# A change to a kernel

A Trainium2 kernel in Tile for eight cores. Each change is traced through the code before it is run; then its result is given, and at the end why.

## The inputs

From the reference program:

~~~python
kernel_name = 'mk_flamingo_gated_d1_seqx_r4_7cbdac'
~~~

The reference program's inputs, by name, type and shape, before any split over the cores:

~~~text
x: bfloat16 [4, 512, 256]
ctx_512: bfloat16 [4, 512, 128]
g_xattn: bfloat16 [1]
g_ffn: bfloat16 [1]
L0_xattn_Wk: bfloat16 [256, 256]
L0_xattn_bk: bfloat16 [256]
L0_xattn_Wq: bfloat16 [256, 256]
L0_xattn_bq: bfloat16 [256]
L0_xattn_Wv: bfloat16 [256, 256]
L0_xattn_bv: bfloat16 [256]
L0_xattn_Wck: bfloat16 [128, 256]
L0_xattn_bck: bfloat16 [256]
L0_xattn_Wcq: bfloat16 [256, 256]
L0_xattn_bcq: bfloat16 [256]
L0_xattn_Wcv: bfloat16 [128, 256]
L0_xattn_bcv: bfloat16 [256]
L0_xattn_Wp: bfloat16 [256, 256]
L0_xattn_bp: bfloat16 [256]
L0_ffn_router_w: bfloat16 [8, 256]
L0_ffn_w1: bfloat16 [8, 256, 512]
L0_ffn_w2: bfloat16 [8, 512, 256]
~~~

## The kernel

This version passes the check below. Lines that stand in the diff are not repeated here, as marked.

~~~python
import numpy as np
import concourse.bass as bass
import concourse.tile as tile
from concourse import mybir
from concourse.kernels.custom_comms.mesh import tile_mesh_allgather_device
F32 = mybir.dt.float32
BF16 = mybir.dt.bfloat16
U32 = mybir.dt.uint32
ACTF = mybir.ActivationFunctionType
ALU = mybir.AluOpType
GROUPS = [list(range(8))]
def input_shard_spec():
    b = ("core_a", "core_b")
    return {"x": (b, None, None), "ctx_512": (b, None, None)}
def _consts():
    m = np.zeros((2, 128, 64), np.float32)
    for p in range(2):
        k = np.arange(128)[:, None]
        i = np.arange(64)[None, :]
        m[p] = (k <= 2 * i + p).astype(np.float32)
    m = np.concatenate([m, m], axis=2)
    ev = np.zeros((128, 2), np.float32)
    r = np.arange(128)
# ... lines 24 to 40 stand in the diff
    from contextlib import ExitStack
# ... lines 42 to 252 stand in the diff
        st2 = T([128, 2, 6], F32, "st2")
        mv2 = T([128, 2, 2], F32, "mv2")
# ... lines 255 to 351 stand in the diff
~~~

## The check

Each version is built for the chip and then run in the instruction-level simulator with its race detector on. The run must end, and the outputs must be finite and agree with the reference within bounds. A version can fail by a data race, a semaphore race, a deadlock, NaN or inf, wrong values, a read of memory that it has not written, or a refusal by the build. The simulator fills memory that was never written with NaN and refuses most reads of bytes that still belong to an earlier tile. Tile gives a tile its slot at its first write; tiles of one tag take their slots in the order in which the code first writes them, while other ready work may be reordered; a deadlock over slots is found when the kernel is built.

## Change 1, to the kernel above

~~~diff
--- before.py
+++ after.py
@@ -24,17 +24,16 @@
     ev[:, 0] = ((r // 16) % 2 == 0)
     ev[:, 1] = ((r // 16) % 2 == 1)
     io = np.tile(np.arange(8, dtype=np.float32)[None], (128, 1))
-    misc = np.concatenate([ev, io], axis=1)
-    return m, misc, np.eye(128, dtype=np.float32)
+    misc = np.concatenate([ev, io, np.eye(128, dtype=np.float32)], axis=1)
+    return m, misc
 def kernel(tc, ins, outs):
     nc = tc.nc
     out = outs[0]
     pid = nc.partition_id()
     par = pid % 2
-    mask_np, misc_np, eye_np = _consts()
+    mask_np, misc_np = _consts()
     mask_d = nc.inline_tensor(mask_np)
     misc_d = nc.inline_tensor(misc_np)
-    eye_d = nc.inline_tensor(eye_np)
     x, ctx = ins["x"], ins["ctx_512"]
     W = {k[len("L0_xattn_"):]: v for k, v in ins.items() if k.startswith("L0_xattn_")}
     rw, w1, w2 = ins["L0_ffn_router_w"], ins["L0_ffn_w1"], ins["L0_ffn_w2"]
@@ -42,211 +41,195 @@
     with ExitStack() as es:
         cst = es.enter_context(tc.tile_pool(name="cst", bufs=1))
         wk = es.enter_context(tc.tile_pool(name="wk", bufs=2))
-        psS = es.enter_context(tc.tile_pool(name="psS", bufs=2, space=bass.MemoryType.PSUM))
-        psA = es.enter_context(tc.tile_pool(name="psA", bufs=2, space=bass.MemoryType.PSUM))
-        psM = es.enter_context(tc.tile_pool(name="psM", bufs=2, space=bass.MemoryType.PSUM))
+        psS = es.enter_context(tc.tile_pool(name="psS", bufs=3, space=bass.MemoryType.PSUM))
+        psA = es.enter_context(tc.tile_pool(name="psA", bufs=1, space=bass.MemoryType.PSUM))
+        psM = es.enter_context(tc.tile_pool(name="psM", bufs=1, space=bass.MemoryType.PSUM))
         def T(shape, dt, name):
             return cst.tile(shape, dt, name=name)
+        def WT(shape, dt, tag, bufs=2):
+            return wk.tile(shape, dt, tag=tag, name=tag, bufs=bufs)
+        def PS():
+            return psS.tile([128, 2, 512], F32, tag="s", name="s")
+        def PM(shape, dt):
+            return psM.tile(shape, dt, tag="m", name="m")
+        def PA():
+            return psA.tile([128, 512], F32, tag="a", name="a")
         xs = T([128, 4, 256], BF16, "xs")
         xv = x[0].rearrange("(t p) c -> p t c", p=128)
+        misc = T([128, 138], F32, "misc")
+        cs = T([128, 4, 128], BF16, "cs")
         nc.sync.dma_start(xs[:, 0:2, :], xv[:, 0:2, :])
-        nc.scalar.dma_start(xs[:, 2:4, :], xv[:, 2:4, :])
-        cs = T([128, 4, 128], BF16, "cs")
+        nc.scalar.dma_start(misc[:], misc_d[:, :])
         nc.sync.dma_start(cs[:], ctx[0].rearrange("(t p) c -> p t c", p=128))
-        eyef = T([128, 128], F32, "eyef")
-        nc.scalar.dma_start(eyef[:], eye_d[:, :])
-        misc = T([128, 10], F32, "misc")
-        nc.gpsimd.dma_start(misc[:], misc_d[:, :])
-        wt = {}
+        eyef = misc[:, 10:138]
+        wt, bt = {}, {}
         def loadw(n, eng):
             kk = W[n].shape[0] // 128
             t = T([128, kk, 256], BF16, "w_" + n)
             eng.dma_start(t[:], W[n].rearrange("(k p) o -> p k o", p=128))
             wt[n] = t
-        loadw("Wck", nc.sync)
+        def loadb(n, eng):
+            t = T([128, 2], BF16, "b_" + n)
+            eng.dma_start(t[:], W[n].rearrange("(c p) -> p c", p=128))
+            bt[n] = t
+        neghalf = T([128, 4], F32, "neghalf")
+        nc.gpsimd.memset(neghalf[:], -0.5)
+        loadb("bcq", nc.gpsimd)
+        loadb("bck", nc.gpsimd)
+        loadw("Wck", nc.scalar)
         loadw("Wcq", nc.scalar)
+        nc.sync.dma_start(xs[:, 2:4, :], xv[:, 2:4, :])
         loadw("Wcv", nc.sync)
-        loadw("Wk", nc.scalar)
+        loadw("Wk", nc.sync)
         loadw("Wq", nc.sync)
         loadw("Wv", nc.sync)
         loadw("Wp", nc.sync)
-        bt = {}
-        for n in ("bcq", "bck", "bq", "bk", "bv", "bcv"):
-            t = T([128, 2], BF16, "b_" + n)
-            nc.gpsimd.dma_start(t[:], W[n].rearrange("(c p) -> p c", p=128))
-            bt[n] = t
-        mask = T([128, 1, 128], BF16, "mask")
-        nc.gpsimd.dma_start(mask[:], mask_d[bass.ds(par, 1), :, :].rearrange("o p f -> p o f"))
-        gx = T([128, 2], BF16, "gx")
-        nc.gpsimd.dma_start(gx[:, 0:1], ins["g_xattn"][None, :].broadcast_to([128, 1]))
-        nc.gpsimd.dma_start(gx[:, 1:2], ins["g_ffn"][None, :].broadcast_to([128, 1]))
-        bpb = T([128, 256], BF16, "bpb")
-        nc.gpsimd.dma_start(bpb[:], W["bp"][None, :].broadcast_to([128, 256]))
-        rws = T([8, 256], BF16, "rws")
-        nc.gpsimd.dma_start(rws[:], rw[:, :])
         xq = T([128, 2, 256], BF16, "xq")
         xqv = x[0].rearrange("(t i two) c -> i t two c", t=2, two=2)
-        nc.gpsimd.dma_start(xq[:], xqv[:, :, bass.ds(par, 1), :].rearrange("i t o c -> i t (o c)"))
         w1s, w2s = [], []
         for e in range(8):
             a = T([128, 2, 512], BF16, f"w1_{e}")
             nc.sync.dma_start(a[:], w1[e].rearrange("(k p) f -> p k f", p=128))
+            w1s.append(a)
+        for e in range(8):
             b = T([128, 4, 256], BF16, f"w2_{e}")
             nc.sync.dma_start(b[:], w2[e].rearrange("(k p) f -> p k f", p=128))
-            w1s.append(a)
             w2s.append(b)
         eyeb = T([128, 128], BF16, "eyeb")
-        nc.vector.tensor_copy(eyeb[:], eyef[:])
-        neghalf = T([128, 4], F32, "neghalf")
-        nc.gpsimd.memset(neghalf[:], -0.5)
-        tg = T([128, 2], F32, "tg")
-        nc.scalar.activation(tg[:], gx[:], ACTF.Tanh)
-        va = {}
-        for n in ("v", "cv"):
-            va[n] = T([128, 4, 16, 17], BF16, "va_" + n)
-            nc.gpsimd.memset(va[n][:, :, :, 16:17], 1.0)
-        ps0 = [T([128, 4, 256], BF16, f"p0_{i}") for i in range(2)]
-        ps1 = [T([128, 2, 512], BF16, f"p1_{i}") for i in range(2)]
-        for t in ps0 + ps1:
-            nc.gpsimd.memset(t[:, :, 0:64], 0.0)
-        pcs = [T([128, 2, 512], BF16, f"pc_{i}") for i in range(2)]
-        bvs = T([128, 2], F32, "bvs")
-        nc.gpsimd.tensor_tensor(bvs[:], bt["bv"][:], bt["bcv"][:], ALU.add)
+        nc.vector.tensor_copy(eyeb[:], eyef)
         st = T([128, 4, 6], F32, "st")
         mv = T([128, 4, 2], F32, "mv")
         rs = T([128, 4], F32, "rs")
         rst = T([128, 4], F32, "rst")
         xn = T([128, 4, 256], BF16, "xn")
         xnT = T([128, 2, 512], BF16, "xnT")
-        for h in range(2):
+        def ln1_stats(h):
             for t in (2 * h, 2 * h + 1):
                 nc.vector.bn_stats(st[:, t, :], xs[:, t, :])
                 nc.vector.bn_aggr(mv[:, t, :], st[:, t, :])
             sl = slice(2 * h, 2 * h + 2)
             nc.vector.tensor_scalar(rs[:, sl], mv[:, sl, 1], 1e-5, None, ALU.add)
             nc.gpsimd.tensor_tensor(rst[:, sl], rs[:, sl], neghalf[:, sl], ALU.pow)
+        def ln1_apply(h):
             for t in (2 * h, 2 * h + 1):
                 nc.vector.tensor_scalar(xn[:, t, :], xs[:, t, :], mv[:, t, 0:1], rst[:, t:t + 1],
                                         ALU.subtract, ALU.mult)
-            pt = psM.tile([128, 2, 256], BF16, tag="m")
+        def ln1_T(h, pt):
             for k in range(2):
                 for t in range(2):
                     nc.tensor.transpose(pt[:, k, t * 128:(t + 1) * 128],
                                         xn[:, 2 * h + t, k * 128:(k + 1) * 128], eyeb[:])
-            nc.vector.tensor_copy(xnT[:, :, h * 256:(h + 1) * 256], pt[:])
-        cT = T([128, 512], BF16, "cT")
-        pt = psA.tile([128, 512], BF16, tag="a")
-        for t in range(4):
-            nc.tensor.transpose(pt[:, t * 128:(t + 1) * 128], cs[:, t, :], eyeb[:])
-        nc.scalar.copy(cT[:], pt[:])
+            nc.vector.tensor_copy(xnT[:, :, h * 256:(h + 1) * 256], pt)
         xnq = xnT.rearrange("c k (i two) -> c k i two", two=2)
-        def proj_k(n, src, kk, bias, dst):
-            for c in range(2):
-                pk = psS.tile([128, 1024], F32, tag="s")
-                for k in range(kk):
-                    rhs = src[:, k, :] if kk == 2 else src[:, :]
-                    nc.tensor.matmul(pk[:, 0:512], lhsT=wt[n][:, k, c * 128:(c + 1) * 128], rhs=rhs,
-                                     start=(k == 0), stop=(k == kk - 1))
-                nc.scalar.activation(dst[:, c, :], pk[:, 0:512], ACTF.Identity, bias=bias[:, c:c + 1])
-        def proj_q(n, bias, dst):
-            for c in range(2):
-                pq = psM.tile([128, 256], F32, tag="m")
-                for k in range(2):
-                    nc.tensor.matmul(pq[:], lhsT=wt[n][:, k, c * 128:(c + 1) * 128],
-                                     rhs=xnq[:, k, :, bass.ds(par, 1)],
-                                     start=(k == 0), stop=(k == 1))
-                for eo in range(2):
-                    nc.vector.tensor_scalar(dst[:, c, eo, :], pq[:], bias[:, c:c + 1],
-                                            misc[:, eo:eo + 1], ALU.add, ALU.mult)
-        def proj_v(n, src, kk, dst):
-            for t in range(4):
-                pv = psM.tile([128, 256], F32, tag="m")
-                for k in range(kk):
-                    lhs = src[:, k, t * 128:(t + 1) * 128] if kk == 2 else src[:, t * 128:(t + 1) * 128]
-                    nc.tensor.matmul(pv[:], lhsT=lhs, rhs=wt[n][:, k, :], start=(k == 0), stop=(k == kk - 1))
-                nc.vector.tensor_copy(dst[:, t, :, 0:16], pv.rearrange("p (h d) -> p h d", d=16))
-        bf = {}
-        for n in ("bcq", "bck", "bq", "bk"):
-            bf[n] = T([128, 2], F32, "bf_" + n)
-            nc.vector.tensor_copy(bf[n][:], bt[n][:])
         kcT = T([128, 2, 512], BF16, "kcT")
         kT = T([128, 2, 512], BF16, "kT")
         qcm = T([128, 2, 2, 256], BF16, "qcm")
         qm = T([128, 2, 2, 256], BF16, "qm")
-        proj_k("Wck", cT, 1, bf["bck"], kcT)
-        proj_q("Wcq", bf["bcq"], qcm)
-        proj_v("Wcv", cT, 1, va["cv"])
-        proj_k("Wk", xnT, 2, bf["bk"], kT)
-        proj_q("Wq", bf["bq"], qm)
-        proj_v("Wv", xnT, 2, va["v"])
-        xres = T([128, 2, 256], F32, "xres")
-        bps = T([128, 256], F32, "bps")
-        nc.vector.tensor_scalar(bps[:], bpb[:], tg[:, 0:1], None, ALU.mult)
-        for t in range(2):
-            nc.vector.tensor_tensor(xres[:, t, :], xq[:, t, :], bps[:], ALU.add)
-        rwT = T([128, 2, 8], F32, "rwT")
-        prw = psA.tile([128, 2, 8], BF16, tag="a")
-        for k in range(2):
-            nc.tensor.transpose(prw[:, k, :], rws[:, k * 128:(k + 1) * 128], eyeb[0:8, 0:8])
-        nc.vector.tensor_copy(rwT[:], prw[:])
-        cnt = {"n": 0}
-        def S_mm(out_ap, ksrc, qsrc, h, blk, q0, qn):
-            c, hh = divmod(h, 8)
-            s, eo = divmod(hh, 2)
-            nc.tensor.matmul(out_ap, lhsT=ksrc[32 * s:32 * s + 32, c, blk * 128:(blk + 1) * 128],
-                             rhs=qsrc[32 * s:32 * s + 32, c, eo, q0:q0 + qn], start=True, stop=True)
-        def PV_mm(acc, h, P_ap, vsrc, blk, first, last):
-            nc.tensor.matmul(acc[:, h * 17:h * 17 + 17], lhsT=P_ap, rhs=vsrc[:, blk, h, :],
-                             start=first, stop=last)
-        def cross_unit(t, u, acc):
+        va = {}
+        def proj_k(n, src, kk, bias, dst, c, pk, ev):
+            for k in range(kk):
+                rhs = src[:, k, :] if kk == 2 else src[:, :]
+                nc.tensor.matmul(pk, lhsT=wt[n][:, k, c * 128:(c + 1) * 128], rhs=rhs,
+                                 start=(k == 0), stop=(k == kk - 1))
+            if ev == "a":
+                nc.scalar.activation(dst[:, c, :], pk, ACTF.Identity, bias=bias[:, c:c + 1])
+            else:
+                nc.vector.tensor_scalar(dst[:, c, :], pk, bias[:, c:c + 1], None, ALU.add)
+        def proj_q(n, bias, dst, c, q0, qn, pq):
+            for k in range(2):
+                nc.tensor.matmul(pq, lhsT=wt[n][:, k, c * 128:(c + 1) * 128],
+                                 rhs=xnq[:, k, q0:q0 + qn, bass.ds(par, 1)],
+                                 start=(k == 0), stop=(k == 1))
+            for eo in range(2):
+                nc.vector.tensor_scalar(dst[:, c, eo, q0:q0 + qn], pq, bias[:, c:c + 1],
+                                        misc[:, eo:eo + 1], ALU.add, ALU.mult)
+        def proj_v(n, src, kk, dst, t, pv):
+            for k in range(kk):
+                lhs = src[:, k, t * 128:(t + 1) * 128] if kk == 2 else src[:, t * 128:(t + 1) * 128]
+                nc.tensor.matmul(pv, lhsT=lhs, rhs=wt[n][:, k, :], start=(k == 0), stop=(k == kk - 1))
+            nc.vector.tensor_copy(dst[:, t, :, 0:16], pv.rearrange("p (h d) -> p h d", d=16))
+        bf = {}
+        for n in ("bcq", "bck", "bq", "bk"):
+            bf[n] = T([128, 2], F32, "bf_" + n)
+        cT = T([128, 512], BF16, "cT")
+        ps0 = [T([128, 4, 256], BF16, f"p0_{i}") for i in range(3)]
+        ps1 = [T([128, 2, 512], BF16, f"p1_{i}") for i in range(3)]
+        pcs = [T([128, 2, 512], BF16, f"pc_{i}") for i in range(3)]
+        mask = T([128, 1, 128], BF16, "mask")
+        class Unit:
+            pass
+        def heads2(u):
             c, i = divmod(u, 4)
-            ha = 8 * c + [0, 1, 4, 5][i]
-            hb = ha + 2
-            s = psS.tile([128, 2, 512], F32, tag="s")
-            for j in range(4):
-                for b, h in enumerate((ha, hb)):
-                    S_mm(s[:, b, j * 128:(j + 1) * 128], kcT, qcm, h, j, t * 128, 128)
-            P = pcs[u % 2]
-            nc.scalar.activation(P[:], s[:], ACTF.Exp, scale=0.25)
-            for b, h in enumerate((ha, hb)):
-                for j in range(4):
-                    PV_mm(acc, h, P[:, b, j * 128:(j + 1) * 128], va["cv"], j, j == 0, j == 3)
-        def self0_unit(u, acc):
-            c, i = divmod(u, 2)
-            heads = [8 * c + 4 * i + d for d in range(4)]
-            s = psS.tile([128, 2, 512], F32, tag="s")
+            ha = 8 * c + (0, 4, 1, 5)[i]
+            return ha, ha + 2
+        def mk(kind, t, u):
+            U = Unit()
+            U.kind, U.t, U.u = kind, t, u
+            if kind == "c":
+                U.heads = heads2(u)
+                U.ksrc, U.qsrc, U.v = kcT, qcm, "cv"
+                U.blocks = [(j, j * 128, t * 128, 128, j * 128) for j in range(4)]
+                U.P = pcs[u % 3]
+            elif t == 0:
+                U.heads = tuple(4 * u + d for d in range(4))
+                U.ksrc, U.qsrc, U.v = kT, qm, "v"
+                U.blocks = [(1, 0, 64, 64, 0), (0, 64, 0, 128, 128)]
+                U.P = ps0[u % 3]
+            else:
+                U.heads = heads2(u)
+                U.ksrc, U.qsrc, U.v = kT, qm, "v"
+                U.blocks = [(3, 0, 192, 64, 0), (2, 64, 128, 128, 128), (0, 192, 128, 128, 256),
+                            (1, 320, 128, 128, 384)]
+                U.P = ps1[u % 3]
+            return U
+        def S_ops(U):
+            U.s = PS()
+            nh = len(U.heads)
+            res = []
             for b in range(2):
-                for d in range(2):
-                    h = heads[2 * b + d]
-                    S_mm(s[:, b, d * 256:d * 256 + 64], kT, qm, h, 1, 64, 64)
-                    S_mm(s[:, b, d * 256 + 64:d * 256 + 192], kT, qm, h, 0, 0, 128)
-            P = ps0[u % 2]
-            nc.scalar.activation(P[:, :, 64:256],
-                                 s.rearrange("p b (d f) -> p (b d) f", f=256)[:, :, 0:192],
-                                 ACTF.Exp, scale=0.25)
-            nc.vector.tensor_tensor(P[:, :, 64:192], P[:, :, 64:192],
-                                    mask[:].broadcast_to([128, 4, 128]), ALU.mult)
-            for k, h in enumerate(heads):
-                PV_mm(acc, h, P[:, k, 0:128], va["v"], 1, True, False)
-                PV_mm(acc, h, P[:, k, 128:256], va["v"], 0, False, True)
-        def self1_unit(u, acc):
-            c, i = divmod(u, 4)
-            ha = 8 * c + [0, 1, 4, 5][i]
-            hb = ha + 2
-            s = psS.tile([128, 2, 512], F32, tag="s")
-            for j, (o, q0, qn) in ((3, (0, 192, 64)), (2, (64, 128, 128)), (0, (192, 128, 128)), (1, (320, 128, 128))):
-                for b, h in enumerate((ha, hb)):
-                    S_mm(s[:, b, o:o + qn], kT, qm, h, j, q0, qn)
-            P = ps1[u % 2]
-            nc.scalar.activation(P[:, :, 64:512], s[:, :, 0:448], ACTF.Exp, scale=0.25)
-            nc.vector.tensor_tensor(P[:, :, 64:192], P[:, :, 64:192],
-                                    mask[:].broadcast_to([128, 2, 128]), ALU.mult)
-            for b, h in enumerate((ha, hb)):
-                for n, j in enumerate((3, 2, 0, 1)):
-                    PV_mm(acc, h, P[:, b, n * 128:(n + 1) * 128], va["v"], j, n == 0, n == 3)
+                ops = []
+                hs = U.heads[b:b + 1] if nh == 2 else U.heads[2 * b:2 * b + 2]
+                for d, h in enumerate(hs):
+                    c, hh = divmod(h, 8)
+                    s, eo = divmod(hh, 2)
+                    for (j, o, q0, qn, _) in U.blocks:
+                        base = o + d * 256
+                        ops.append((U.s[:, b, base:base + qn],
+                                    U.ksrc[32 * s:32 * s + 32, c, j * 128:(j + 1) * 128],
+                                    U.qsrc[32 * s:32 * s + 32, c, eo, q0:q0 + qn]))
+                res.append(ops)
+            return res
+        def S_emit(us):
+            lists = []
+            for U in us:
+                lists += S_ops(U)
+            n = max(len(l) for l in lists)
+            for i in range(n):
+                for l in lists:
+                    if i < len(l):
+                        nc.tensor.matmul(l[i][0], lhsT=l[i][1], rhs=l[i][2], start=True, stop=True)
+        def E_emit(U):
+            if U.kind == "c":
+                nc.scalar.activation(U.P[:], U.s[:], ACTF.Exp, scale=0.25)
+            elif U.t == 0:
+                nc.scalar.activation(U.P[:, :, 64:256],
+                                     U.s.rearrange("p b (d f) -> p (b d) f", f=256)[:, :, 0:192],
+                                     ACTF.Exp, scale=0.25)
+                nc.vector.tensor_tensor(U.P[:, :, 64:192], U.P[:, :, 64:192],
+                                        mask[:].broadcast_to([128, 4, 128]), ALU.mult)
+            else:
+                nc.scalar.activation(U.P[:, :, 64:512], U.s[:, :, 0:448], ACTF.Exp, scale=0.25)
+                nc.vector.tensor_tensor(U.P[:, :, 64:192], U.P[:, :, 64:192],
+                                        mask[:].broadcast_to([128, 2, 128]), ALU.mult)
+        def PV_emit(U, acc):
+            for d, h in enumerate(U.heads):
+                n = len(U.blocks)
+                for i, (j, _, _, _, po) in enumerate(U.blocks):
+                    nc.tensor.matmul(acc[:, h * 17:h * 17 + 17], lhsT=U.P[:, d, po:po + 128],
+                                     rhs=va[U.v][:, j, h, :], start=(i == 0), stop=(i == n - 1))
         def norm(acc, dst):
             av = acc[:, 0:272].rearrange("p (h d) -> p h d", d=17)
-            r = wk.tile([128, 16, 1], F32, tag="rden")
+            r = WT([128, 16, 1], F32, "rden")
             nc.vector.reciprocal(r[:], av[:, :, 16:17])
             nc.vector.tensor_tensor(dst.rearrange("p (h d) -> p h d", d=16), av[:, :, 0:16],
                                     r[:].broadcast_to([128, 16, 16]), ALU.mult)
@@ -255,97 +238,260 @@
         x1 = T([128, 2, 256], F32, "x1")
         gates = T([128, 2, 8], F32, "gates")
         x2T = T([128, 2, 2, 128], BF16, "x2T")
-        def attn(t):
-            accc = psA.tile([128, 512], F32, tag="a")
-            yc = wk.tile([128, 256], BF16, tag="yc")
-            for u in range(8):
-                cross_unit(t, u, accc)
-            norm(accc, yc[:])
-            accs = psA.tile([128, 512], F32, tag="a")
-            if t == 0:
-                for u in range(4):
-                    self0_unit(u, accs)
-            else:
-                for u in range(8):
-                    self1_unit(u, accs)
-            ysf = wk.tile([128, 256], BF16, tag="ysf")
-            norm(accs, ysf[:])
-            y = wk.tile([128, 256], BF16, tag="y")
-            nc.vector.tensor_tensor(y[:], ysf[:], yc[:], ALU.add)
-            return y
-        def mid(t, y):
-            py = psM.tile([128, 2, 128], BF16, tag="m")
-            yT = wk.tile([128, 2, 128], BF16, tag="yT")
-            for k in range(2):
-                nc.tensor.transpose(py[:, k, :], y[:, k * 128:(k + 1) * 128], eyeb[:])
-                nc.vector.tensor_scalar(yT[:, k, :], py[:, k, :], bvs[:, k:k + 1], None, ALU.add)
-            pa = psM.tile([128, 256], F32, tag="m")
+        ycT = T([128, 2, 2, 128], BF16, "ycT")
+        hpre = T([128, 8, 512], BF16, "hpre")
+        tg = T([128, 2], F32, "tg")
+        bvs = T([128, 2], F32, "bvs")
+        xres = T([128, 2, 256], F32, "xres")
+        rwT = T([128, 2, 8], F32, "rwT")
+        bpb = T([128, 256], BF16, "bpb")
+        gx = T([128, 2], BF16, "gx")
+        rws = T([8, 256], BF16, "rws")
+        def cross_end(t, acc):
+            yc = WT([128, 256], BF16, "yc")
+            norm(acc, yc[:])
+            return yc
+        def cross_T(t, yc):
+            py = PM([128, 2, 128], BF16)
+            for k in range(2):
+                nc.tensor.transpose(py[:, k, :], yc[:, k * 128:(k + 1) * 128], eyeb[:])
+            for k in range(2):
+                nc.vector.tensor_scalar(ycT[:, t, k, :], py[:, k, :], bvs[:, k:k + 1], None, ALU.add)
+        def mid(t, acc, fill=None):
+            ys = WT([128, 256], BF16, "ys")
+            norm(acc, ys[:])
+            if fill:
+                fill(0)
+            py = PM([128, 2, 128], BF16)
+            for k in range(2):
+                nc.tensor.transpose(py[:, k, :], ys[:, k * 128:(k + 1) * 128], eyeb[:])
+            yT = WT([128, 2, 128], BF16, "yT")
+            nc.vector.tensor_tensor(yT[:], py[:], ycT[:, t], ALU.add)
+            pa = PM([128, 256], F32)
             for k in range(2):
                 nc.tensor.matmul(pa[:], lhsT=yT[:, k, :], rhs=wt["Wp"][:, k, :], start=(k == 0), stop=(k == 1))
             nc.vector.scalar_tensor_tensor(x1[:, t, :], pa[:], tg[:, 0:1], xres[:, t, :], ALU.mult, ALU.add)
             nc.vector.bn_stats(st2[:, t, :], x1[:, t, :])
             nc.vector.bn_aggr(mv2[:, t, :], st2[:, t, :])
-            r0 = wk.tile([128, 2], F32, tag="r0")
+            r0 = WT([128, 2], F32, "r0")
             nc.vector.tensor_scalar(r0[:, 0:1], mv2[:, t, 1:2], 1e-5, None, ALU.add)
             nc.gpsimd.tensor_tensor(r0[:, 1:2], r0[:, 0:1], neghalf[:, 0:1], ALU.pow)
-            xn2 = wk.tile([128, 256], F32, tag="xn2")
+            xn2 = WT([128, 256], F32, "xn2")
             nc.vector.tensor_scalar(xn2[:], x1[:, t, :], mv2[:, t, 0:1], r0[:, 1:2], ALU.subtract, ALU.mult)
-            px = psM.tile([128, 2, 128], F32, tag="m")
-            for k in range(2):
-                nc.tensor.transpose(px[:, k, :], xn2[:, k * 128:(k + 1) * 128], eyef[:])
+            if fill:
+                fill(1)
+            px = PM([128, 2, 128], F32)
+            for k in range(2):
+                nc.tensor.transpose(px[:, k, :], xn2[:, k * 128:(k + 1) * 128], eyef)
             nc.vector.tensor_copy(x2T[:, t, :, :], px[:])
-            x2f = wk.tile([128, 2, 128], F32, tag="x2f")
+            x2f = WT([128, 2, 128], F32, "x2f")
             nc.vector.tensor_copy(x2f[:], px[:])
-            pl = psM.tile([128, 8], F32, tag="m")
+            return x2f
+        def router(t, x2f):
+            pl = PM([128, 8], F32)
             for k in range(2):
                 nc.tensor.matmul(pl[:], lhsT=x2f[:, k, :], rhs=rwT[:, k, :], start=(k == 0), stop=(k == 1))
-            lg = wk.tile([128, 8], F32, tag="lg")
+            lg = WT([128, 8], F32, "lg")
             nc.vector.tensor_copy(lg[:], pl[:])
-            mx = wk.tile([128, 8], F32, tag="mx")
-            ix = wk.tile([128, 8], U32, tag="ix")
+            mx = WT([128, 8], F32, "mx")
+            ix = WT([128, 8], U32, "ix")
             nc.vector.max_with_indices(mx[:], ix[:], lg[:])
-            ixf = wk.tile([128, 2], F32, tag="ixf")
+            ixf = WT([128, 2], F32, "ixf")
             nc.vector.tensor_copy(ixf[:], ix[:, 0:2])
-            d = wk.tile([128, 4], F32, tag="d")
+            d = WT([128, 4], F32, "d")
             nc.vector.tensor_tensor(d[:, 0:1], mx[:, 0:1], mx[:, 1:2], ALU.subtract)
             nc.scalar.activation(d[:, 1:2], d[:, 0:1], ACTF.Tanh, scale=0.5)
-            hg = wk.tile([128, 2], F32, tag="hg")
+            hg = WT([128, 2], F32, "hg")
             nc.vector.tensor_scalar(hg[:, 0:1], d[:, 1:2], 0.5, 0.5, ALU.mult, ALU.add)
             nc.vector.tensor_scalar(hg[:, 1:2], d[:, 1:2], -0.5, 0.5, ALU.mult, ALU.add)
             nc.vector.tensor_scalar(hg[:], hg[:], tg[:, 1:2], None, ALU.mult)
-            gb = wk.tile([128, 2, 8], F32, tag="gb")
+            gb = WT([128, 2, 8], F32, "gb")
             for s in range(2):
                 nc.vector.tensor_scalar(gb[:, s, :], misc[:, 2:10], ixf[:, s:s + 1], hg[:, s:s + 1],
                                         ALU.is_equal, ALU.mult)
             nc.vector.tensor_tensor(gates[:, t, :], gb[:, 0, :], gb[:, 1, :], ALU.add)
-        def moe(t):
-            yacc = x1[:, t, :]
-            o = T([128, 256], BF16, f"o{t}")
-            ya = [T([128, 256], F32, f"ya{t}_{i}") for i in range(2)]
-            for e in range(8):
-                ph = psS.tile([128, 1024], F32, tag="s")
-                for f in range(4):
-                    for k in range(2):
-                        nc.tensor.matmul(ph[:, f * 128:(f + 1) * 128],
-                                         lhsT=w1s[e][:, k, f * 128:(f + 1) * 128], rhs=x2T[:, t, k, :],
-                                         start=(k == 0), stop=(k == 1))
-                hT = wk.tile([128, 512], BF16, tag="hT", bufs=3)
-                nc.scalar.activation(hT[:], ph[:, 0:512], ACTF.Gelu)
-                po = psM.tile([128, 256], F32, tag="m")
-                for f in range(4):
-                    nc.tensor.matmul(po[:], lhsT=hT[:, f * 128:(f + 1) * 128], rhs=w2s[e][:, f, :],
-                                     start=(f == 0), stop=(f == 3))
-                dst = o[:] if e == 7 else ya[e % 2][:]
-                nc.vector.scalar_tensor_tensor(dst, po[:], gates[:, t, e:e + 1], yacc, ALU.mult, ALU.add)
-                yacc = dst
+        def w1_mm(t, e, ph):
+            for f in range(4):
+                for k in range(2):
+                    nc.tensor.matmul(ph[:, f * 128:(f + 1) * 128],
+                                     lhsT=w1s[e][:, k, f * 128:(f + 1) * 128], rhs=x2T[:, t, k, :],
+                                     start=(k == 0), stop=(k == 1))
+        def w2_mm(e, hT, po):
+            for f in range(4):
+                nc.tensor.matmul(po, lhsT=hT[:, f * 128:(f + 1) * 128], rhs=w2s[e][:, f, :],
+                                 start=(f == 0), stop=(f == 3))
+        o_t = [T([128, 256], BF16, f"o{t}") for t in range(2)]
+        ya = [[T([128, 256], F32, f"ya{t}_{i}") for i in range(2)] for t in range(2)]
+        yacc = [x1[:, 0, :], x1[:, 1, :]]
+        def comb(t, e, po):
+            dst = o_t[t][:] if e == 7 else ya[t][e % 2][:]
+            nc.vector.scalar_tensor_tensor(dst, po, gates[:, t, e:e + 1], yacc[t], ALU.mult, ALU.add)
+            yacc[t] = dst
+        def send(t):
             every = T([128, 8, 256], BF16, f"every{t}")
-            tile_mesh_allgather_device(tc, every[:], o[:], "R p f -> S p R f", replica_groups=GROUPS, stream=t)
+            tile_mesh_allgather_device(tc, every[:], o_t[t][:], "R p f -> S p R f", replica_groups=GROUPS, stream=t)
             ov = out.rearrange("b (t i p) c -> t i b (p c)", t=2, p=2)
             nc.sync.dma_start(ov[t], every.rearrange("i (b p) c -> i b (p c)", p=2))
-        with tc.manual_schedule(engines={mybir.EngineType.Activation}):
-            y0 = attn(0)
-            y1 = attn(1)
-            mid(0, y0)
-            mid(1, y1)
-            moe(0)
-            moe(1)
+        ET = mybir.EngineType
+        with tc.manual_schedule(engines={ET.Activation, ET.PE, ET.DVE, ET.Pool}):
+            nc.scalar.preload_act_table(ACTF.Exp)
+            ln1_stats(0)
+            pt = PM([128, 512], BF16)
+            for t in range(4):
+                nc.tensor.transpose(pt[:, t * 128:(t + 1) * 128], cs[:, t, :], eyeb[:])
+            nc.scalar.copy(cT[:], pt[:])
+            for n in ("bcq", "bck"):
+                nc.vector.tensor_copy(bf[n][:], bt[n][:])
+            ln1_apply(0)
+            loadb("bq", nc.gpsimd)
+            loadb("bk", nc.gpsimd)
+            nc.gpsimd.dma_start(gx[:, 0:1], ins["g_xattn"][None, :].broadcast_to([128, 1]))
+            pk = PS()
+            proj_k("Wck", cT, 1, bf["bck"], kcT, 0, pk[:, 0, :], "a")
+            ln1_T(0, PA().bitcast(BF16)[:, 0:512].rearrange("p (k f) -> p k f", k=2))
+            pq = PM([128, 128], F32)
+            proj_q("Wcq", bf["bcq"], qcm, 0, 0, 128, pq[:])
+            proj_k("Wck", cT, 1, bf["bck"], kcT, 1, pk[:, 1, :], "a")
+            units = ([mk("c", 0, u) for u in range(8)] + [mk("s", 0, u) for u in range(4)] +
+                     [mk("c", 1, u) for u in range(8)] + [mk("s", 1, u) for u in range(8)])
+            N = len(units)
+            S_emit(units[0:2])
+            E_emit(units[0])
+            pq = PM([128, 128], F32)
+            proj_q("Wcq", bf["bcq"], qcm, 1, 0, 128, pq[:])
+            ln1_stats(1)
+            nc.gpsimd.dma_start(gx[:, 1:2], ins["g_ffn"][None, :].broadcast_to([128, 1]))
+            va["v"] = T([128, 4, 16, 17], BF16, "va_v")
+            va["cv"] = T([128, 4, 16, 17], BF16, "va_cv")
+            nc.gpsimd.memset(va["cv"][:, :, :, 16:17], 1.0)
+            nc.gpsimd.memset(va["v"][:, :, :, 16:17], 1.0)
+            nc.gpsimd.dma_start(mask[:], mask_d[bass.ds(par, 1), :, :].rearrange("o p f -> p o f"))
+            for t_ in ps0 + ps1:
+                nc.gpsimd.memset(t_[:, :, 0:64], 0.0)
+            loadb("bv", nc.gpsimd)
+            loadb("bcv", nc.gpsimd)
+            nc.gpsimd.dma_start(bpb[:], W["bp"][None, :].broadcast_to([128, 256]))
+            nc.gpsimd.dma_start(xq[:], xqv[:, :, bass.ds(par, 1), :].rearrange("i t o c -> i t (o c)"))
+            nc.gpsimd.dma_start(rws[:], rw[:, :])
+            accs = {}
+            st_ = {}
+            def f_vc(t):
+                pv = PM([128, 256], F32)
+                proj_v("Wcv", cT, 1, va["cv"], t, pv[:])
+            def f_v(t):
+                pv = PM([128, 256], F32)
+                proj_v("Wv", xnT, 2, va["v"], t, pv[:])
+            def f_k(c):
+                pk = PM([128, 512], F32)
+                proj_k("Wk", xnT, 2, bf["bk"], kT, c, pk[:], "d")
+            def f_q(c):
+                pq = PM([128, 256], F32)
+                proj_q("Wq", bf["bq"], qm, c, 0, 256, pq[:])
+            def f_qc1(c):
+                pq = PM([128, 128], F32)
+                proj_q("Wcq", bf["bcq"], qcm, c, 128, 128, pq[:])
+            def f_x23():
+                ln1_apply(1)
+                ln1_T(1, PM([128, 2, 256], BF16))
+            def f_b():
+                for n in ("bq", "bk"):
+                    nc.vector.tensor_copy(bf[n][:], bt[n][:])
+            def f_res():
+                nc.scalar.activation(tg[:], gx[:], ACTF.Tanh)
+                nc.vector.tensor_tensor(bvs[:], bt["bv"][:], bt["bcv"][:], ALU.add)
+                bps = T([128, 256], F32, "bps")
+                nc.vector.tensor_scalar(bps[:], bpb[:], tg[:, 0:1], None, ALU.mult)
+                for t in range(2):
+                    nc.vector.tensor_tensor(xres[:, t, :], xq[:, t, :], bps[:], ALU.add)
+                prw = PM([128, 2, 8], BF16)
+                for k in range(2):
+                    nc.tensor.transpose(prw[:, k, :], rws[:, k * 128:(k + 1) * 128], eyeb[0:8, 0:8])
+                nc.vector.tensor_copy(rwT[:], prw[:])
+            def f_w1(e):
+                ph = PM([128, 512], F32)
+                w1_mm(0, e, ph)
+                nc.vector.tensor_copy(hpre[:, e, :], ph[:])
+            def f_mid0():
+                st_["x2f0"] = mid(0, accs["s0"])
+            def f_router0():
+                router(0, st_["x2f0"])
+            fills = {
+                0: [lambda: f_vc(0), lambda: f_vc(1), lambda: f_vc(2), lambda: f_vc(3)],
+                1: [f_x23], 2: [f_b, lambda: f_k(0)], 3: [lambda: f_q(0)],
+                4: [lambda: f_k(1)], 5: [lambda: f_q(1)],
+                6: [lambda: f_v(0), lambda: f_v(1)], 7: [lambda: f_v(2), lambda: f_v(3)],
+                8: [f_res, lambda: f_qc1(0)], 9: [lambda: f_qc1(1)],
+                10: [lambda: cross_T(0, st_["yc0"])],
+                13: [f_mid0], 14: [f_router0],
+                21: [lambda: cross_T(1, st_["yc1"])],
+            }
+            for e in range(8):
+                fills.setdefault(15 + e + (e > 5), []).append(lambda e=e: f_w1(e))
+            key = lambda U: U.kind + str(U.t)
+            last = {}
+            for i, U in enumerate(units):
+                last[key(U)] = i
+            def after_PV(i):
+                U = units[i]
+                if last[key(U)] == i:
+                    if U.kind == "c":
+                        st_["yc%d" % U.t] = cross_end(U.t, accs[key(U)])
+            def PV(i):
+                U = units[i]
+                if key(U) not in accs:
+                    accs[key(U)] = PA()
+                PV_emit(U, accs[key(U)])
+                after_PV(i)
+            for i in range(0, N, 2):
+                if i > 0:
+                    E_emit(units[i])
+                for f in fills.get(i, []):
+                    f()
+                if i > 0:
+                    PV(i - 1)
+                E_emit(units[i + 1])
+                if i + 2 < N:
+                    S_emit(units[i + 2:i + 4])
+                for f in fills.get(i + 1, []):
+                    f()
+                PV(i)
+            PV(N - 1)
+            hT0 = {}
+            def g0(e):
+                hT0[e] = WT([128, 512], BF16, "hT0", 8)
+                nc.scalar.activation(hT0[e][:], hpre[:, e, :], ACTF.Gelu)
+            for e in range(8):
+                g0(e)
+            def w2pair(t, e, hts):
+                po = PS()
+                for d in range(2):
+                    w2_mm(e + d, hts[e + d], po[:, d, 0:256])
+                for d in range(2):
+                    comb(t, e + d, po[:, d, 0:256])
+            def fill1(n):
+                pass
+            x2f1 = mid(1, accs["s1"], fill1)
+            w2pair(0, 0, hT0)
+            w2pair(0, 2, hT0)
+            router(1, x2f1)
+            w2pair(0, 4, hT0)
+            w2pair(0, 6, hT0)
+            send(0)
+            hT1 = {}
+            def w1pair(e):
+                ph = PS()
+                for d in range(2):
+                    w1_mm(1, e + d, ph[:, d, :])
+                h = WT([128, 2, 512], BF16, "hT1", 4)
+                nc.scalar.activation(h[:], ph[:], ACTF.Gelu)
+                for d in range(2):
+                    hT1[e + d] = h[:, d, :]
+            w1pair(0)
+            w1pair(2)
+            w2pair(1, 0, hT1)
+            w1pair(4)
+            w2pair(1, 2, hT1)
+            w1pair(6)
+            w2pair(1, 4, hT1)
+            w2pair(1, 6, hT1)
+            send(1)
~~~

### Trace

1. The diff in order, without judgement.
 - `_consts`: the identity moves into `misc`, which becomes [128, 138]; `eyef = misc[:, 10:138]`.
 - Pools: `psS` 3 slots of two banks, `psA` 1, `psM` 1; helpers `PS`, `PM`, `PA`, `WT`.
 - Loads: biases by `loadb`, `w1` before `w2`, several DMAs move to Pool inside the scheduled block.
 - LN1 splits into `ln1_stats`, `ln1_apply`, `ln1_T`; projections take their PSUM target from the caller.
 - Attention becomes `units`, with `S_emit`, `E_emit`, `PV_emit`; three P buffers per kind.
 - `mid` splits into `cross_T`, `mid`, `router`; MoE becomes `hpre`, `w2pair`, `w1pair`.
 - The manual schedule now covers Activation, PE, DVE and Pool.

2. PSUM space. `PS` is [128, 2, 512] F32 = 4096 bytes = two banks, times 3 = 6. `psA` holds 2048 bytes = one, `psM` one at most ([128, 512] F32 in `f_k` and `f_w1`). The sum is 8, exactly the eight 2 KiB banks the Trainium skill gives per partition. It fits with nothing spare.

3. Constants. Columns 0:2 are `ev`, 2:10 the index row, 10:138 the identity.

4. Does the single `a` slot lock up under in-order engines? First user: `ln1_T(0, PA()...)`, emptied by its `tensor_copy`. Units are c0 at 0..7, s0 at 8..11, c1 at 12..19, s1 at 20..27.
 - At i=8, `PV(7)` ends c0 and `cross_end` reads it; then `PV(8)` opens s0.
 - At i=12, `PV(11)` ends s0; `fills[13]` runs `f_mid0`, whose `norm` reads it; then `PV(12)` opens c1.
 - At i=20, `PV(19)` ends c1 with `cross_end`, then `PV(20)` opens s1; `mid(1, accs["s1"])` reads it after `PV(N - 1)`.
 Each reader is written before the next opener, so no cycle forms.

5. The `s` ring. `pk` takes slot 0, units 0 and 1 take slots 1 and 2. At i=0, `E_emit(units[1])` precedes `S_emit(units[2:4])`; unit 2 waits for the two Identity activations on `pk`, unit 3 for E(0). At i=2, units 4 and 5 need E(1) and E(2), both already written. At i=24, units 26 and 27 need E(23) and E(24), likewise earlier. In the tail each `po` is emptied by its two `comb` lines and each `ph` by its Gelu before a third later tile wants the slot. PE therefore only ever waits on work written earlier.

6. The `m` slot. Every `PM` has its last reader written before the next `PM`: in `mid`, `py` ends at `yT`, `pa` at `x1`, `px` at `x2f`; `f_vc`, `f_q`, `f_k`, `f_w1` each end in their DVE copy. `pt` ends at `nc.scalar.copy(cT[:], pt[:])`, ahead of `pq`.

7. Can interleaved score matmuls put two row tiles into one bank? The Trainium skill warns that TensorE writes from different row tiles into one bank × quadrant collide. `heads2(0)` is (0, 2), so s=0 in bank 0 and s=1 in bank 1; `heads2(1)` is (4, 6), s=2 and s=3 in the other tile's banks. Units 2 and 3: (1, 3), (5, 7), again four rows in four banks. Self t=0, u=0: heads 0 and 1 share s=0 in bank 0, heads 2 and 3 share s=1 in bank 1. Kinds come in even counts (8, 4, 8, 8), so no pair mixes. A bank sees one row tile per tenancy.

8. `first_mm` effects. A start clears the bits of the whole bank, on the 32-partition quadrants its output touches. `PV_emit` finishes a head's blocks before the next head; `w1_mm` finishes each f before the next; `w2pair` uses bank d for each expert. No open group is cut.

9. Producers before readers.
 - `qcm` queries 0..127: c=0 before `S_emit(units[0:2])`, c=1 just after it, first read by unit 4. Queries 128..255: fills 8 and 9, read from unit 12, emitted at i=10.
 - `xnT` second half: `f_x23` at fill 1, before `f_k(0)` at fill 2. Its `ln1_stats(1)` precedes the loop.
 - `kT`, `qm`: fills 2 to 5; units 8 and 9 emitted at i=6. `va["v"]`: fills 6 and 7; `PV(8)` at i=8.
 - `va["cv"]`: `f_vc` at fill 0; `PV(0)` at the end of i=0. Column 16 is memset before the loop.
 - `bvs`, `tg`, `xres`: `f_res` at fill 8; `cross_T` at 10, `mid` at 13. `rwT` there too, `router` at 14.
 - `x2T[:, 0]` at 13; `f_w1` from 15 to 20, then 22 and 23. All eight `hpre` rows exist before `g0`.

10. P buffers. `ps0` columns 0:64 are zeroed once and Exp writes only 64:256; `ps1` similarly 64:512. For t=0 the score columns 0:64 (block 1, queries 64..127) and 64:192 (block 0) land at P 64:128 and 128:256, matching `po` 0 and 128. For t=1 widths 64, 128, 128, 128 end at 448, matching `s[:, :, 0:448]`. Unwritten score columns are never read.

11. Arithmetic. `ycT` holds yc transposed plus `bvs`, then `ys` transposed is added: the same sum as before. `hpre` adds a bf16 rounding before Gelu, a small loss. `comb` alternates `ya` and ends in `o_t` at e=7; step e never overwrites its own input.

12. Tags. `hT0` has 8 slots for 8 tiles, `hT1` 4 slots for 4 pairs; `hT1[e + d]` are slices of those. New SBUF is about 8 KiB each for `hpre`, `hT0`, `hT1` plus 6 KiB of extra P buffers; weights are 32 KiB. Far under 208 KiB.

13. Operand legality. `tensor_tensor(yT[:], py[:], ycT[:, t], ...)` has one PSUM input. Pool touches SBUF only. Does `ln1_T(1, PM(...))` hand a tile without `[:]` to `tensor_copy`, and `PA().bitcast(BF16)` rely on a tile method? The view of [128, 1024] cut to 512 and split by k=2 has the right shape. Tiles are already used directly with `.rearrange`; whether the builder takes the bare tile, and `preload_act_table`, is not settled by printed lines.

14. Sends. Both cores' programs issue `send(0)` then `send(1)`, streams 0 and 1, with separate `every` tiles. The last Pool arithmetic, in `mid(1)`, precedes `send(0)`, so no local compute is queued on Pool behind a collective wait. The collective's body is not printed.

15. Weighing: no certain fault is found. The riskiest new access is the reuse of the single `a` bank across accumulators, closed by `norm(acc, ys[:])` at `fills[13]` standing ahead of `PV(12)`. Remaining doubt rests on the bare tile operand and builder calls, then on slots. The forecast is a pass.

Verdict before the run: it passes the check (chance of passing: 77 in 100).

### Result

The version passed the check.

## Why change 1 passed

A near version read memory that it had not written, or went out of bounds:

~~~text
concourse.bass_interp.WorkerFailure: Worker process crashed during simulation: 1 (exit code 1), 2 (exit code 1), 3 (exit code 1), 4 (exit code 1), 5 (exit code 1), 6 (exit code 1), 7 (exit code 1), 8 (exit code 1)
Worker 1 raised RuntimeError: Attempt to read data for psum tensor a_560 (id: 35) accessed memory that's potentially conflicting with
- a_353 (line 56, id: 15)
(The other workers' errors are in this exception's `raised`, and on stderr.)
~~~

From that version to this one:

~~~diff
--- before.py
+++ after.py
@@ -423,9 +423,9 @@
                 8: [f_res, lambda: f_qc1(0)], 9: [lambda: f_qc1(1)],
                 10: [lambda: cross_T(0, st_["yc0"])],
-                12: [f_mid0], 13: [f_router0],
+                13: [f_mid0], 14: [f_router0],
                 21: [lambda: cross_T(1, st_["yc1"])],
             }
             for e in range(8):
-                fills.setdefault(14 + e + (e > 5), []).append(lambda e=e: f_w1(e))
+                fills.setdefault(15 + e + (e > 5), []).append(lambda e=e: f_w1(e))
             key = lambda U: U.kind + str(U.t)
             last = {}
~~~

After the first transposes, the single `psA` bank holds c0, s0, c1 and s1 in turn, and `norm` must read s0 after its last write and before c1 takes the slot. Units 8..11 are s0, but `PV(11)` comes late: at i=12 the loop runs `E_emit(units[12])`, the fills of 12, `PV(11)`, `E_emit(units[13])`, `S_emit(units[14:16])`, the fills of 13, then `PV(12)`. So `13: [f_mid0]` stands between the last s0 write and c1's first write.

The near version had `12: [f_mid0]`. An even fill runs before `PV(i - 1)`, so `norm(acc, ys[:])` was written when unit 11's heads 12..15, columns 204..271 of 272, had not yet been accumulated. The read therefore touched bytes of the slot that the new tile had not written. The message says this: `a_560` is read while bytes still conflict with `a_353`. The ids fit: counted in the order in which the scheduled block calls `PM`, `PS` and `PA`, the 15th PSUM tile is c0's accumulator, opened at `PV(0)`, and the 35th is s0's, opened at `PV(8)`. The rule comes from the check: most reads of bytes still belonging to an earlier tile are refused.

Moving the router to 14 and `f_w1` to 15 onward keeps them behind `mid`, which writes `x2T`.

On a chip. No chip run of this version is shown, and a pass in the simulator leaves that open.

The trace in hindsight. The forecast was right. Step 4 decided it: "At i=12, `PV(11)` ends s0; `fills[13]` runs `f_mid0`", then `PV(12)` opens c1. Step 15 repeats only the later half of that window, "ahead of `PV(12)`"; the near version broke the earlier half.

Step 14's "Both cores' programs" is false: `GROUPS = [list(range(8))]` makes eight. Step 1's "several DMAs move to Pool" is false too: the loads of `gx`, `mask`, `bpb`, `xq`, `rws` and the biases were on `nc.gpsimd` before, and only their place in the program changes. Step 12's "weights are 32 KiB" counts `w1` and `w2` alone; the seven projection matrices add 6 KiB, which does not change its conclusion. These numbers recount: 6 + 1 + 1 banks, 28 units, score widths summing to 448, fills 15 to 20 then 22 and 23.

Step 13 left the bare tile operand, the `bitcast` and `preload_act_table` open, and step 14 the unprinted collective body; the result settles that they pass this check.

To carry over. When work is moved into numbered fill slots of a software-pipelined loop, expand the trip around each hand-over and check that an accumulator's reader stands after its last accumulating call and before the next tile of that slot is first written; even and odd slots can fall on different sides of that call.
